# Macaron layer: ternary half-step FFNs around rotary block-causal attention

A Trainium2 kernel in raw Bass, and a series of changes to it. Each change is traced through the code, then its result is given.

The kernel runs once per batch entry inside a `Fori` on every engine: a half-step ternary FFN, rotary attention over 16 heads in four groups, and a second half-step FFN. The attention part is a Python-unrolled loop of `LAST_STEP` steps, and each engine issues its share of projections, row maxima, scores, exponentials and context sums at a fixed lag from the step on `pe`. Projection n = 4g + m ends at step 12n + 5 in PSUM bank 7 (`pp`), is rotated into `t1`, split into fp16 high and low parts in `rhl`, and sent through the DRAM buffer `spread` into one of three `qst`/`kst` sets. The same bank holds the transposed row maxima, copied to `mrows`, and later some output products. Semaphores alone order the engines, and nearly every wait inside the `Fori` counts from a per-batch base such as `b * 16`.

## The inputs

The reference program's inputs, by name, type and shape:

~~~text
L0_attn_x: float32 [2, 1024, 512]
L0_attn_w_q: float32 [512, 512]
L0_attn_w_k: float32 [512, 512]
L0_attn_w_v: float32 [512, 512]
L0_attn_w_o: float32 [512, 512]
L0_ffn_weight: float32 [512, 512]
L0_ffn_bias: float32 [512]
L0_ffn_ln_gamma: float32 [512]
L0_ffn_ln_beta: float32 [512]
~~~

## The kernel

This version passes the check below.

~~~python
from contextlib import ExitStack
import concourse.bass as bass
from concourse import mybir
F32 = mybir.dt.float32
F16 = mybir.dt.float16
ALU = mybir.AluOpType
ACT = mybir.ActivationFunctionType
AX = mybir.AxisListType
BATCH, T, C, HEADS = 2, 1024, 512, 16
D = C // HEADS
P = 128
TILES = T // P
CC = C // P
HALF = 512
BLOCKS = T // HALF
GH = P // D
GROUPS = HEADS // GH
SETS = 3
LN_EPS = 1e-5
Q_EPS = 1e-5
W_SCALE = 64.0
QK_SCALE = 16.0
CTX_SCALE = 16.0
EXP_SCALE = float(D) ** -0.5 / (QK_SCALE * QK_SCALE)
MAX_SCALE = 2048.0
MASK_ROW = 3 * D
MAX_ROW = MASK_ROW + TILES
ROWS_A = MAX_ROW
ROWS_B = MAX_ROW + 2
STEPS = 48
A_START, B_START = 6, 18
SUM_LAG, PV_LAG = 6, 8
P_PLACES = 3
A_ORDER = [(i, half) for i in range(TILES) for half in range(i // 4 + 1)]
A_UNITS = len(A_ORDER)
B_ORDER = [(half, j) for half in range(BLOCKS) for j in range(4 * half + 4)]
LAST_STEP = STEPS * (GROUPS + 2) + B_START + PV_LAG + 2
O_START = STEPS * (GROUPS + 1) + B_START + 28
DVE_LINKS = 3 * TILES + 2 * HEADS
def macaron(nc, x, w_q, w_k, w_v, w_o, w_f, bias, gamma, beta, cos_t, sin_t, ident_in, ident16_in,
            q_rows, k_rows, spread, out):
    ctx = ExitStack()
    with ctx:
        def sb(name, shape, dt):
            return ctx.enter_context(nc.sbuf_tensor(name, shape, dt))
        def sem(name):
            return ctx.enter_context(nc.semaphore(name))
        xs = sb("xs", [P, TILES, C], F32)
        xh = sb("xh", [P, CC, T], F16)
        xl = sb("xl", [P, CC, T], F16)
        vs = sb("vs", [P, TILES, C], F32)
        ch = sb("ch", [P, GROUPS, T], F16)
        cl = sb("cl", [P, GROUPS, T], F16)
        wh = sb("wh", [P, 4, CC, C], F16)
        wl = sb("wl", [P, 4, CC, C], F16)
        wt = sb("wt", [P, CC, C], F16)
        cos_s = sb("cos_s", [P, T], F32)
        sin_s = sb("sin_s", [P, T], F32)
        qst = sb("qst", [P, SETS, GH, T], F16)
        kst = sb("kst", [P, SETS, GH, T], F16)
        rhl = sb("rhl", [P, 2, 2, HALF], F16)
        t1 = sb("t1", [P, 2, HALF], F32)
        big = sb("big", [P, 32 * 256], F32)
        y = big[:, 0:4096].rearrange("p (b t c) -> p b t c", b=2, t=4)
        f = big[:, 4096:8192].rearrange("p (b c n) -> p b c n", b=BLOCKS, c=CC)
        probs = big[:, 0:6144].rearrange("p (s h n) -> p s h n", s=P_PLACES, h=GH)
        rot = big[:, 6144:7168].rearrange("p (s n) -> p s n", s=2)
        rec = big[:, 7168:7680]
        cf = big[:, 7680:8192]
        fh, fl = xh, xl
        stage = [xs[:, 4:8, :],
                 qst[:, 0, :, :].rearrange("p h t -> p (h t)").bitcast(F32).rearrange("p (a b) -> p a b", a=4),
                 ch[:, :, :].rearrange("p g t -> p (g t)").bitcast(F32).rearrange("p (a b) -> p a b", a=4),
                 cl[:, :, :].rearrange("p g t -> p (g t)").bitcast(F32).rearrange("p (a b) -> p a b", a=4)]
        wf_s = xs[:, 0:4, :]
        wtg = xl[:, 0:2, :].rearrange("p a t -> p (a t)").rearrange("p (a b) -> p a b", a=4)
        biasb = sb("biasb", [P, C], F32)
        ident = sb("ident", [P, P], F32)
        ident16 = sb("ident16", [P, P], F16)
        ones = sb("ones", [P, P], F32)
        gam = sb("gam", [P, CC], F32)
        bet = sb("bet", [P, CC], F32)
        sums = sb("sums", [P, 4], F32)
        stats = sb("stats", [P, TILES, 6], F32)
        mv = sb("mv", [P, TILES, 2], F32)
        var_e = sb("var_e", [P, TILES], F32)
        half_neg = sb("half_neg", [P, TILES], F32)
        rstd = sb("rstd", [P, TILES], F32)
        rmax = sb("rmax", [P, HEADS * A_UNITS], F32)
        mparts = sb("mparts", [P, 2, 2, TILES], F16)
        mrows = sb("mrows", [2 * TILES, 2, P], F16)
        hold = sb("hold", [P, 6], F32)
        bank = [ctx.enter_context(nc.psum_tensor(f"bank{i}", [P, HALF], F32)) for i in range(8)]
        pa = bank[0:3]
        pb = bank[3:5]
        acc = bank[5]
        psum = bank[6]
        pp = bank[7]
        tr = [t[:, :] for t in bank[0:4]]
        pf = [bank[4], bank[6]]
        pv = [bank[5], bank[6]]
        pw = [bank[7], bank[2]] * 2 + [bank[7], bank[5]] * 2
        s_const = sem("s_const")
        s_bias = sem("s_bias")
        s_w = [sem(f"s_w{i}") for i in range(5)]
        s_rows = sem("s_rows")
        s_pool0 = sem("s_pool0")
        s_abs = sem("s_abs")
        s_tot = sem("s_tot")
        s_tern = sem("s_tern")
        s_wh = sem("s_wh")
        s_wl = sem("s_wl")
        s_x = [sem(f"s_x{i}") for i in range(BLOCKS)]
        s_link = sem("s_link")
        s_aggr = sem("s_aggr")
        s_var = sem("s_var")
        s_rstd = sem("s_rstd")
        s_y = sem("s_y")
        s_xb = sem("s_xb")
        s_ytr = sem("s_ytr")
        s_f = sem("s_f")
        s_fl = sem("s_fl")
        s_ffn = sem("s_ffn")
        s_xup = sem("s_xup")
        s_xtr = sem("s_xtr")
        s_xh = sem("s_xh")
        s_xl = sem("s_xl")
        s_v = sem("s_v")
        s_vs = sem("s_vs")
        s_proj = sem("s_proj")
        s_rot = sem("s_rot")
        s_spread = [sem(f"s_spread{i}") for i in range(2)]
        s_rope = sem("s_rope")
        s_rh = sem("s_rh")
        s_rl = sem("s_rl")
        s_stack = [sem(f"s_stack{i}") for i in range(4)]
        s_qa = sem("s_qa")
        s_max = sem("s_max")
        s_mp = sem("s_mp")
        s_mtr = sem("s_mtr")
        s_mrows = sem("s_mrows")
        s_mdma = [sem(f"s_mdma{i}") for i in range(GH)]
        s_qb = sem("s_qb")
        s_eb = sem("s_eb")
        s_sum = sem("s_sum")
        s_pv = sem("s_pv")
        s_ln = sem("s_ln")
        s_rec = sem("s_rec")
        s_cf = sem("s_cf")
        s_ch = sem("s_ch")
        s_cl = sem("s_cl")
        s_o = sem("s_o")
        s_oup = sem("s_oup")
        s_out = sem("s_out")
        STORED = 16 * TILES
        block = ctx.enter_context(nc.Block())
        def proj_unit(k, lag=0):
            g, r = divmod(k - lag, STEPS)
            if 0 <= g < GROUPS and r % A_UNITS < 6:
                return g, r // A_UNITS, r % A_UNITS
        def proj_after(k, lag):
            u = proj_unit(k, lag)
            return u[:2] if u and u[2] == 5 else None
        def v_unit(k, lag=0):
            g, r = divmod(k - lag, STEPS)
            if 0 <= g < BLOCKS and r % A_UNITS >= 6:
                return 4 * g + r // A_UNITS, r % A_UNITS - 6
        def o_unit(k, lag=0):
            r, i = divmod(k - lag - O_START, 6)
            if 0 <= r < 4:
                return r, i
        def a_unit(k):
            g, r = divmod(k - A_START, STEPS)
            if 1 <= g <= GROUPS:
                return g - 1, r // A_UNITS, *A_ORDER[r % A_UNITS]
        def max_head(k, lag):
            t = a_unit(k - lag)
            return t[:2] if t and t[2:] == A_ORDER[-1] else None
        def b_unit(k):
            g, r = divmod(k - B_START, STEPS)
            if 2 <= g < GROUPS + 2:
                half, j = B_ORDER[r // GH]
                q0 = max(half * HALF, j * P)
                return g - 2, r // GH, r % GH, half, j, q0, (half + 1) * HALF - q0
        def pv_step(k, lag):
            t = b_unit(k - lag)
            return (t[0], t[1], *t[3:]) if t and t[2] == 0 else None
        def ctx_half(k, lag=1):
            s = pv_step(k - lag, PV_LAG)
            return (s[0], s[2]) if s and s[3] == 4 * s[2] + 3 else None
        @block.sync
        def _(sp):
            sp.dma_start(wf_s, w_f.rearrange("(a p) o -> p a o", p=P)).then_inc(s_w[4], 16)
            sp.sem_inc(s_o, 1)
            sp.sem_inc(s_out, 16)
            with sp.Fori(0, BATCH) as b:
                sp.wait_ge(s_o, b * TILES + 1)
                for bl in range(BLOCKS):
                    sp.dma_start(vs[:, 4 * bl:4 * bl + 4, :],
                                 x[bass.ds(b, 1), bl * HALF:(bl + 1) * HALF, :].rearrange("b (t p) c -> p (b t) c", p=P)
                                 ).then_inc(s_x[bl], 16)
                for k in range(LAST_STEP):
                    if u := proj_after(k, 6):
                        g, m = u
                        n = 4 * g + m
                        sp.wait_ge(s_rl, b * 16 + n + 1)
                        if n >= 2:
                            g2, m2 = divmod(n - 2, 4)
                            sp.wait_ge(s_stack[m2], (b * GROUPS + g2 + 1) * 16)
                        low, again = (slice(0, 3, 2), 1) if m % 2 else (slice(0, 2), 2)
                        sp.dma_start(spread[n % 2, low].rearrange("a p t -> p a t"), rhl[:, n % 2, :, :]
                                     ).then_inc(s_spread[n % 2], 16)
                        sp.dma_start(spread[n % 2, again], rhl[:, n % 2, 0, :]).then_inc(s_spread[n % 2], 16)
                    if u := proj_after(k, 9):
                        g, m = u
                        n = 4 * g + m
                        dst, cols = (kst if m % 2 else qst), slice(m // 2 * HALF, (m // 2 + 1) * HALF)
                        sp.wait_ge(s_spread[n % 2], (b * 8 + n // 2 + 1) * 32)
                        if g >= SETS:
                            sp.wait_ge(s_qb, b * STEPS * GROUPS + STEPS * (g - SETS + 1))
                        sp.dma_start(dst[0:MASK_ROW, g % SETS, :, cols],
                                     spread[n % 2].rearrange("a (d h) t -> (a d) h t", h=GH)).then_inc(s_stack[m], 16)
                    if e := max_head(k, 6):
                        g, h = e
                        n = GH * g + h
                        sp.wait_ge(s_mrows, b * 16 + n + 1)
                        sp.dma_start(qst[MAX_ROW:ROWS_B, g % SETS, h, :], mrows[:, n % 2, :]).then_inc(s_mdma[h], 16)
        @block.gpsimd
        def _(pool):
            pool.memset(ones[:, :], 1.0).then_inc(s_pool0, 1)
            pool.memset(half_neg[:, :], -0.5).then_inc(s_pool0, 1)
            pool.wait_ge(s_pool0, 2)
            pool.wait_ge(s_bias, 16)
            pool.tensor_scalar(biasb[:, :], biasb[:, :], 0.5, None, ALU.mult).then_inc(s_pool0, 1)
            pool.wait_ge(s_pool0, 3)
            with pool.Fori(0, BATCH) as b:
                def rstd_of(bl, i):
                    cols = slice(4 * bl, 4 * bl + 4)
                    pool.wait_ge(s_var, b * 6 + i + 1)
                    pool.tensor_tensor(rstd[:, cols], var_e[:, cols], half_neg[:, cols], ALU.pow).then_inc(s_rstd, 1)
                def add_bias(bl, n, rows):
                    pool.wait_ge(s_y, b * 24 + n)
                    for r in range(4 * bl, 4 * bl + 4):
                        pool.tensor_tensor(xs[:, r, :], rows[:, r, :], biasb[:, :], ALU.add).then_inc(s_xb, 1)
                rstd_of(0, 0)
                rstd_of(1, 1)
                pool.wait_ge(s_out, b * STORED + 16)
                add_bias(0, 4, vs)
                add_bias(1, 8, vs)
                rstd_of(0, 2)
                rstd_of(1, 3)
                for k in range(LAST_STEP):
                    if u := proj_after(k, 2):
                        n = 4 * u[0] + u[1]
                        pool.wait_ge(s_rot, b * 16 + n + 1)
                        pool.tensor_tensor(t1[:, n % 2, :], t1[:, n % 2, :], rot[:, n % 2, :], ALU.add).then_inc(s_rope, 1)
                    if u := proj_after(k, 5):
                        n = 4 * u[0] + u[1]
                        pool.wait_ge(s_rh, b * 16 + n + 1)
                        pool.tensor_tensor(rhl[:, n % 2, 1, :], t1[:, n % 2, :], rhl[:, n % 2, 0, :], ALU.subtract
                                           ).then_inc(s_rl, 1)
                    if c := ctx_half(k, 5):
                        g, half = c
                        cols = slice(half * HALF, (half + 1) * HALF)
                        pool.wait_ge(s_ch, b * 8 + 2 * g + half + 1)
                        pool.tensor_tensor(cl[:, g, cols], cf, ch[:, g, cols], ALU.subtract).then_inc(s_cl, 1)
                for bl in range(BLOCKS):
                    rstd_of(bl, 4 + bl)
                    add_bias(bl, 20 + 4 * bl, xs)
                pool.wait_ge(s_xup, b * 16 + 16)
        @block.scalar
        def _(act):
            nc.scalar.preload_act_table_set("natural_log_exp_and_others")
            for i, w in enumerate((w_q, w_k, w_v, w_o)):
                act.dma_start(stage[i], w.rearrange("(a p) o -> p a o", p=P)).then_inc(s_w[i], 16)
            act.dma_start(biasb[:, :], bias.broadcast_to([P, C])).then_inc(s_bias, 16)
            act.dma_start(ident[:, :], ident_in).then_inc(s_const, 16)
            act.dma_start(ident16[:, :], ident16_in).then_inc(s_const, 16)
            act.dma_start(gam[:, :], gamma).then_inc(s_const, 16)
            act.dma_start(bet[:, :], beta).then_inc(s_const, 16)
            act.dma_start(cos_s[:, :], cos_t).then_inc(s_const, 16)
            act.dma_start(sin_s[:, :], sin_t).then_inc(s_const, 16)
            for i in range(4):
                act.wait_ge(s_w[i], 16)
                nc.scalar.activation(wh[:, i, :, :], stage[i], ACT.Copy, scale=W_SCALE).then_inc(s_wh, 1)
            act.wait_ge(s_wl, 2)
            for stack, first, last, rows in ((qst, MASK_ROW, MAX_ROW, q_rows), (kst, MASK_ROW, ROWS_B, k_rows)):
                act.dma_start(stack[first:last, :, :, :].rearrange("r s h t -> r (s h) t"),
                              rows.rearrange("r (a t) -> r a t", a=1).broadcast_to([last - first, SETS * GH, T])
                              ).then_inc(s_rows, 16)
            with act.Fori(0, BATCH) as b:
                def scale_shift(n_t):
                    bl = n_t // CC % 2
                    cols = slice(bl * HALF, (bl + 1) * HALF)
                    for cc in range(CC):
                        act.wait_ge(s_ytr, b * 16 + n_t + cc + 1)
                        nc.scalar.activation(fh[:, cc, cols], tr[cc], ACT.Identity, bias=bet[:, cc:cc + 1],
                                             scale=gam[:, cc:cc + 1])
                        nc.scalar.activation(f[:, bl, cc, :], tr[cc], ACT.Identity, bias=bet[:, cc:cc + 1],
                                             scale=gam[:, cc:cc + 1]).then_inc(s_f, 1)
                def x_high(bl):
                    for cc in range(CC):
                        act.wait_ge(s_xtr, b * 8 + CC * bl + cc + 1)
                        nc.scalar.activation(xh[:, cc, bl * HALF:(bl + 1) * HALF], tr[cc], ACT.Copy).then_inc(s_xh, 1)
                act.wait_ge(s_const, 16 * 6)
                scale_shift(0)
                scale_shift(CC)
                x_high(0)
                x_high(1)
                for k in range(LAST_STEP):
                    if (v := v_unit(k, 1)) and v[1] == 5:
                        r = v[0]
                        act.wait_ge(s_v, b * TILES + r + 1)
                        nc.scalar.activation(vs[:, r, :], pv[r % 2][:, :], ACT.Copy, scale=1.0 / W_SCALE).then_inc(s_vs, 1)
                    if t := b_unit(k):
                        g, st, h, half, j, q0, n = t
                        u = STEPS * g + GH * st + h
                        act.wait_ge(s_qb, b * 192 + u + 1)
                        if 12 * g + st >= P_PLACES:
                            act.wait_ge(s_pv, b * 48 + 12 * g + st + 1 - P_PLACES)
                        nc.scalar.activation(probs[:, st % P_PLACES, h, 0:n], pb[u % 2][:, 0:n], ACT.Exp,
                                             scale=EXP_SCALE).then_inc(s_eb, 1)
                    if u := proj_after(k, 4):
                        n = 4 * u[0] + u[1]
                        act.wait_ge(s_rope, b * 16 + n + 1)
                        if n >= 2:
                            act.wait_ge(s_spread[n % 2], (b * 8 + n // 2) * 32)
                        nc.scalar.activation(rhl[:, n % 2, 0, :], t1[:, n % 2, :], ACT.Copy).then_inc(s_rh, 1)
                    if c := ctx_half(k, 0):
                        n = 2 * c[0] + c[1]
                        act.wait_ge(s_sum, b * 48 + 12 * c[0] + 4 + 8 * c[1])
                        if n:
                            act.wait_ge(s_cf, b * 8 + n)
                        nc.scalar.activation(rec, psum[:, :], ACT.Ln).then_inc(s_ln, 1)
                        act.wait_ge(s_ln, b * 8 + n + 1)
                        nc.scalar.activation(rec, rec, ACT.Exp, scale=-1.0).then_inc(s_rec, 1)
                    if c := ctx_half(k, 4):
                        g, half = c
                        act.wait_ge(s_cf, b * 8 + 2 * g + half + 1)
                        nc.scalar.activation(ch[:, g, half * HALF:(half + 1) * HALF], cf, ACT.Copy).then_inc(s_ch, 1)
                scale_shift(2 * CC)
                scale_shift(3 * CC)
                for r in range(TILES):
                    act.wait_ge(s_xup, b * 16 + TILES + r + 1)
                    act.dma_start(out[bass.ds(b, 1), r * P:(r + 1) * P, :].rearrange("b p c -> p (b c)"), xs[:, r, :]).then_inc(s_out, 16)
            act.wait_ge(s_out, BATCH * STORED + 16)
        @block.vector
        def _(dve):
            dve.wait_ge(s_w[4], 16)
            nc.vector.tensor_reduce(sums[:, 0:1], wf_s, AX.XY, ALU.add, apply_absolute_value=True).then_inc(s_abs, 1)
            dve.wait_ge(s_tot, 1)
            nc.vector.tensor_scalar(sums[:, 1:2], pp[:, 0:1], 1.0 / (C * C), Q_EPS, ALU.mult, ALU.add).then_inc(s_abs, 1)
            dve.wait_ge(s_abs, 2)
            nc.vector.tensor_scalar(sums[:, 2:3], sums[:, 1:2], 0.5, None, ALU.mult).then_inc(s_abs, 1)
            nc.vector.tensor_scalar(sums[:, 3:4], sums[:, 1:2], -0.5, None, ALU.mult).then_inc(s_abs, 1)
            dve.wait_ge(s_abs, 4)
            nc.vector.tensor_scalar(wtg, wf_s, sums[:, 2:3], None, ALU.is_gt).then_inc(s_abs, 1)
            dve.wait_ge(s_abs, 5)
            nc.vector.scalar_tensor_tensor(wt[:, :, :], wf_s, sums[:, 3:4], wtg, ALU.is_lt, ALU.subtract).then_inc(s_tern, 1)
            for i in range(4):
                dve.wait_ge(s_wh, i + 1)
                nc.vector.scalar_tensor_tensor(wl[:, i, :, :], stage[i], W_SCALE, wh[:, i, :, :],
                                               ALU.mult, ALU.subtract).then_inc(s_wl, 1)
            with dve.Fori(0, BATCH) as b:
                links = [0]
                def link(ins):
                    links[0] += 1
                    ins.then_inc(s_link, 1)
                    dve.wait_ge(s_link, b * DVE_LINKS + links[0])
                def statistics(bl, n, mul, add, rows=xs):
                    for r in range(4 * bl, 4 * bl + 4):
                        last = nc.vector.bn_stats(stats[:, r, :], rows[:, r, :])
                        last = last.then_inc(s_link, 1)
                        links[0] += 1
                    dve.wait_ge(s_link, b * DVE_LINKS + links[0])
                    nc.vector.memset(hold[:, n - 1:n], 0.0)
                    for r in range(4 * bl, 4 * bl + 4):
                        nc.vector.bn_aggr(mv[:, r, :], stats[:, r, :]).then_inc(s_aggr, 1)
                    dve.wait_ge(s_aggr, b * 24 + 4 * n)
                    cols = slice(4 * bl, 4 * bl + 4)
                    nc.vector.tensor_scalar(var_e[:, cols], mv[:, cols, 1], mul, add, ALU.mult, ALU.add).then_inc(s_var, 1)
                def normalize(bl, n, n_tr, rows=xs):
                    dve.wait_ge(s_rstd, b * 6 + n)
                    if n_tr:
                        dve.wait_ge(*n_tr)
                    for r in range(4 * bl, 4 * bl + 4):
                        nc.vector.tensor_scalar(y[:, bl, r % 4, :], rows[:, r, :], mv[:, r, 0:1], rstd[:, r:r + 1],
                                                ALU.subtract, ALU.mult).then_inc(s_y, 1)
                def f_low(n):
                    bl = n // CC % 2
                    cols = slice(bl * HALF, (bl + 1) * HALF)
                    for cc in range(CC):
                        dve.wait_ge(s_f, b * 16 + n + cc + 1)
                        nc.vector.tensor_tensor(fl[:, cc, cols], f[:, bl, cc, :], fh[:, cc, cols], ALU.subtract
                                                ).then_inc(s_fl, 1)
                def ffn_update(bl, n):
                    for i, r in enumerate(range(4 * bl, 4 * bl + 4)):
                        dve.wait_ge(s_ffn, b * 16 + n + i + 1)
                        dve.wait_ge(s_xb, b * 16 + n + i + 1)
                        nc.vector.scalar_tensor_tensor(xs[:, r, :], pf[r % 2][:, :], -0.5, xs[:, r, :],
                                                       ALU.mult, ALU.add).then_inc(s_xup, 1)
                def attention_update(r):
                    dve.wait_ge(s_o, b * TILES + r + 2)
                    nc.vector.scalar_tensor_tensor(xs[:, r, :], pw[r][:, :], 1.0 / (CTX_SCALE * W_SCALE),
                                                   xs[:, r, :], ALU.mult, ALU.add).then_inc(s_oup, 1)
                TWICE = (1 + LN_EPS, LN_EPS * LN_EPS)
                for bl in range(BLOCKS):
                    dve.wait_ge(s_x[bl], b * 16 + 16)
                    statistics(bl, 1 + bl, *TWICE, vs)
                for bl in range(BLOCKS):
                    normalize(bl, 1 + bl, None, vs)
                for bl in range(BLOCKS):
                    f_low(4 * bl)
                for bl in range(BLOCKS):
                    ffn_update(bl, 4 * bl)
                    dve.wait_ge(s_xup, b * 16 + 4 * bl + 4)
                    statistics(bl, 3 + bl, 1.0, LN_EPS)
                for bl in range(BLOCKS):
                    normalize(bl, 3 + bl, (s_ytr, b * 16 + 4 * bl + 4))
                for bl in range(BLOCKS):
                    for cc in range(CC):
                        n = CC * bl + cc
                        dve.wait_ge(s_xh, b * 8 + n + 1)
                        cols = slice(bl * HALF, (bl + 1) * HALF)
                        nc.vector.tensor_tensor(xl[:, cc, cols], tr[cc], xh[:, cc, cols], ALU.subtract).then_inc(s_xl, 1)
                for k in range(LAST_STEP):
                    if t := a_unit(k):
                        g, h, i, half = t
                        u = STEPS * g + k - A_START - STEPS * (g + 1)
                        at = A_UNITS * (GH * g + h) + i + 4 * half
                        dve.wait_ge(s_qa, b * 192 + u + 1)
                        n = min(HALF, (i + 1) * P - half * HALF)
                        nc.vector.tensor_reduce(rmax[:, at:at + 1], pa[u % 3][:, 0:n], AX.X, ALU.max,
                                                negate=True).then_inc(s_max, 1)
                    if u := proj_after(k, 1):
                        n = 4 * u[0] + u[1]
                        cols = slice(u[1] // 2 * HALF, (u[1] // 2 + 1) * HALF)
                        dve.wait_ge(s_proj, b * 16 + n + 1)
                        if n >= 2:
                            dve.wait_ge(s_rl, b * 16 + n - 1)
                        nc.vector.tensor_tensor(t1[:, n % 2, :], pp[:, :], cos_s[:, cols], ALU.mult)
                        H2 = P // 2
                        nc.vector.tensor_tensor(rot[0:H2, n % 2, :], pp[H2:P, :], sin_s[H2:P, cols], ALU.mult)
                        nc.vector.tensor_tensor(rot[H2:P, n % 2, :], pp[0:H2, :], sin_s[0:H2, cols], ALU.mult
                                                ).then_inc(s_rot, 1)
                    if (o := o_unit(k, 1)) and o[1] == 5:
                        attention_update(o[0])
                    if e := max_head(k, 1):
                        n = GH * e[0] + e[1]
                        s, at = n % 2, A_UNITS * n
                        dve.wait_ge(s_max, b * 192 + A_UNITS * (n + 1))
                        if n >= 2:
                            dve.wait_ge(s_mtr, b * 16 + n - 1)
                        link(nc.vector.tensor_tensor(rmax[:, at + 4:at + 8], rmax[:, at + 4:at + 8],
                                                     rmax[:, at + 8:at + 12], ALU.min))
                        link(nc.vector.tensor_scalar(mparts[:, s, 0, :], rmax[:, at:at + 8], 1.0 / MAX_SCALE, None, ALU.mult))
                        nc.vector.scalar_tensor_tensor(mparts[:, s, 1, :], rmax[:, at:at + 8], 1.0 / MAX_SCALE,
                                                       mparts[:, s, 0, :], ALU.mult, ALU.subtract).then_inc(s_mp, 1)
                    if e := max_head(k, 5):
                        n = GH * e[0] + e[1]
                        dve.wait_ge(s_mtr, b * 16 + n + 1)
                        if n >= 2:
                            g2, h2 = divmod(n - 2, GH)
                            dve.wait_ge(s_mdma[h2], (b * GROUPS + g2 + 1) * 16)
                        nc.vector.tensor_copy(mrows[:, n % 2, :], pp[0:2 * TILES, 0:P // 2].bitcast(F16)).then_inc(s_mrows, 1)
                    if c := ctx_half(k, 2):
                        n = 2 * c[0] + c[1]
                        dve.wait_ge(s_rec, b * 8 + n + 1)
                        dve.wait_ge(s_pv, b * 48 + 12 * c[0] + 4 + 8 * c[1])
                        if n:
                            dve.wait_ge(s_cl, b * 8 + n)
                        nc.vector.scalar_tensor_tensor(cf, acc[:, :], CTX_SCALE, rec, ALU.mult, ALU.mult).then_inc(s_cf, 1)
                dve.wait_ge(s_oup, b * TILES + 4)
                statistics(0, 5, *TWICE)
                normalize(0, 5, None)
                attention_update(4)
                attention_update(5)
                attention_update(6)
                f_low(8)
                attention_update(7)
                dve.wait_ge(s_oup, b * TILES + TILES)
                statistics(1, 6, *TWICE)
                normalize(1, 6, None)
                ffn_update(0, 8)
                f_low(12)
                ffn_update(1, 12)
                assert links[0] == DVE_LINKS, links
        @block.tensor
        def _(pe):
            pe.wait_ge(s_pool0, 1)
            pe.wait_ge(s_abs, 1)
            nc.tensor.matmul(pp[:, 0:1], ones[:, :], sums[:, 0:1], start=True, stop=True).then_inc(s_tot, 1)
            pe.wait_ge(s_const, 16 * 6)
            pe.wait_ge(s_tern, 1)
            pe.wait_ge(s_wl, 4)
            pe.wait_ge(s_rows, 32)
            with pe.Fori(0, BATCH) as b:
                def y_chunks(bl, s_done):
                    for cc in range(CC):
                        for r in range(4):
                            last = nc.tensor.transpose(tr[cc][:, r * P:(r + 1) * P], y[:, bl, r, cc * P:(cc + 1) * P],
                                                       ident[:, :])
                        last.then_inc(s_done, 1)
                def ffn_products(bl, n):
                    pe.wait_ge(s_fl, b * 16 + n + CC)
                    for i in range(4):
                        if n + i >= 2:
                            pe.wait_ge(s_xup, b * 16 + n + i - 1)
                        for a, part in enumerate((fh, fl)):
                            for cc in range(CC):
                                last = nc.tensor.matmul(pf[i % 2][:, :], part[:, cc, (4 * bl + i) * P:(4 * bl + i + 1) * P], wt[:, cc, :],
                                                        start=(a == 0 and cc == 0), stop=(a == 1 and cc == CC - 1))
                        last.then_inc(s_ffn, 1)
                def output_products(r, ns):
                    for n in ns:
                        a, g = divmod(n, GROUPS)
                        last = nc.tensor.matmul(pw[r][:, :], (ch, cl)[PASSES[a][0]][:, g, r * P:(r + 1) * P],
                                                (wh, wl)[PASSES[a][1]][:, 3, g, :], start=(n == 0), stop=(n == 3 * GROUPS - 1))
                    if ns[-1] == 3 * GROUPS - 1:
                        last.then_inc(s_o, 1)
                PASSES = [(0, 0), (1, 0), (0, 1)]
                pe.wait_ge(s_y, b * 24 + 4)
                y_chunks(0, s_ytr)
                pe.wait_ge(s_y, b * 24 + 8)
                pe.wait_ge(s_f, b * 16 + 4)
                y_chunks(1, s_ytr)
                ffn_products(0, 0)
                ffn_products(1, 4)
                for bl in range(BLOCKS):
                    pe.wait_ge(s_y, b * 24 + 12 + 4 * bl)
                    if bl:
                        pe.wait_ge(s_xl, b * 8 + 4)
                    else:
                        pe.wait_ge(s_f, b * 16 + 8)
                    y_chunks(bl, s_xtr)
                xp, wp = (xh, xl), (wh, wl)
                evacuated = 0
                transposed = 0
                for k in range(LAST_STEP):
                    if t := b_unit(k):
                        g, st, h, half, j, q0, n = t
                        u = STEPS * g + GH * st + h
                        if st == 0:
                            pe.wait_ge(s_mdma[h], (b * GROUPS + g + 1) * 16)
                        if u >= 2:
                            pe.wait_ge(s_eb, b * 192 + u - 1)
                        nc.tensor.matmul(pb[u % 2][:, 0:n], kst[0:ROWS_B, g % SETS, h, j * P:(j + 1) * P],
                                         qst[0:ROWS_B, g % SETS, h, q0:q0 + n], start=True, stop=True).then_inc(s_qb, 1)
                    if t := a_unit(k):
                        g, h, i, half = t
                        u = STEPS * g + k - A_START - STEPS * (g + 1)
                        if h == 0:
                            for m in range(2 + 2 * (i // 4)):
                                pe.wait_ge(s_stack[m], (b * GROUPS + g + 1) * 16)
                        if u >= 3:
                            pe.wait_ge(s_max, b * 192 + u - 2)
                        n = min(HALF, (i + 1) * P - half * HALF)
                        nc.tensor.matmul(pa[u % 3][:, 0:n], qst[0:ROWS_A, g % SETS, h, i * P:(i + 1) * P],
                                         kst[0:ROWS_A, g % SETS, h, half * HALF:half * HALF + n],
                                         start=True, stop=True).then_inc(s_qa, 1)
                    if u := proj_unit(k):
                        g, m, i = u
                        if i == 0:
                            if g == 0:
                                pe.wait_ge(s_xl, b * 8 + 4 * (m // 2) + 4)
                            if evacuated:
                                pe.wait_ge(s_rot, b * 16 + evacuated)
                            if transposed:
                                pe.wait_ge(s_mrows, b * 16 + transposed)
                        for n in (2 * i, 2 * i + 1):
                            a, cc = divmod(n, CC)
                            xw, ww = PASSES[a]
                            last = nc.tensor.matmul(pp[:, :], wp[ww][:, m % 2, cc, g * P:(g + 1) * P],
                                                    xp[xw][:, cc, m // 2 * HALF:(m // 2 + 1) * HALF],
                                                    start=(n == 0), stop=(n == 3 * CC - 1))
                        if i == 5:
                            last.then_inc(s_proj, 1)
                            evacuated += 1
                    if o := o_unit(k):
                        r, i = o
                        if i == 0 and r == 0:
                            pe.wait_ge(s_mrows, b * 16 + 16)
                            pe.wait_ge(s_max, b * 192 + 192)
                            pe.wait_ge(s_cl, b * 8 + 7)
                        if i == 0 and r >= 2:
                            pe.wait_ge(s_oup, b * TILES + r - 1)
                        output_products(r, (2 * i, 2 * i + 1))
                    if v := v_unit(k):
                        r, i = v
                        if i == 0:
                            if r == 0:
                                pe.wait_ge(s_xup, b * 16 + 8)
                            if r >= 2:
                                pe.wait_ge(s_vs, b * TILES + r - 1)
                            if r >= 4:
                                pe.wait_ge(s_xl, b * 8 + 8)
                        for n in (2 * i, 2 * i + 1):
                            a, cc = divmod(n, CC)
                            last = nc.tensor.matmul(pv[r % 2][:, :], xp[PASSES[a][0]][:, cc, r * P:(r + 1) * P],
                                                    wp[PASSES[a][1]][:, 2, cc, :], start=(n == 0), stop=(n == 3 * CC - 1))
                        if i == 5:
                            last.then_inc(s_v, 1)
                    if e := max_head(k, 4):
                        n = GH * e[0] + e[1]
                        if evacuated:
                            pe.wait_ge(s_rot, b * 16 + evacuated)
                        pe.wait_ge(s_mp, b * 16 + n + 1)
                        if transposed:
                            pe.wait_ge(s_mrows, b * 16 + transposed)
                        nc.tensor.transpose(pp[0:2 * TILES, 0:P // 2].bitcast(F16),
                                            mparts[:, n % 2, :, :].rearrange("p a t -> p (a t)"),
                                            ident16[:, :]).then_inc(s_mtr, 1)
                        transposed += 1
                    if t := pv_step(k, SUM_LAG):
                        g, st, half, j, q0, n = t
                        pe.wait_ge(s_eb, b * 192 + STEPS * g + GH * (st + 1))
                        if st == 0 and g == 0:
                            pe.wait_ge(s_vs, b * TILES + TILES)
                        if j == 0 and (g or half):
                            pe.wait_ge(s_ln, b * 8 + 2 * g + half)
                        for h in range(GH):
                            last = nc.tensor.matmul(psum[h * D:(h + 1) * D, q0 - half * HALF:HALF], ones[:, 0:D],
                                                    probs[:, st % P_PLACES, h, 0:n], start=(j == 0), stop=(j == 4 * half + 3),
                                                    skip_group_check=True)
                        last.then_inc(s_sum, 1)
                    if t := pv_step(k, PV_LAG):
                        g, st, half, j, q0, n = t
                        if j == 0 and (g or half):
                            pe.wait_ge(s_cf, b * 8 + 2 * g + half)
                        for h in range(GH):
                            last = nc.tensor.matmul(acc[h * D:(h + 1) * D, q0 - half * HALF:HALF],
                                                    vs[:, j, (GH * g + h) * D:(GH * g + h + 1) * D],
                                                    probs[:, st % P_PLACES, h, 0:n], start=(j == 0), stop=(j == 4 * half + 3),
                                                    skip_group_check=True)
                        last.then_inc(s_pv, 1)
                pe.wait_ge(s_cl, b * 8 + 8)
                for r in range(4, TILES):
                    pe.wait_ge(s_oup, b * TILES + r - 1)
                    output_products(r, range(3 * GROUPS))
                    if r == 5:
                        pe.wait_ge(s_y, b * 24 + 20)
                        y_chunks(0, s_ytr)
                ffn_products(0, 8)
                pe.wait_ge(s_y, b * 24 + 24)
                pe.wait_ge(s_f, b * 16 + 12)
                y_chunks(1, s_ytr)
                ffn_products(1, 12)
                pe.wait_ge(s_xup, b * 16 + 16)
_INS = ["L0_attn_x", "L0_attn_w_q", "L0_attn_w_k", "L0_attn_w_v", "L0_attn_w_o", "L0_ffn_weight",
        "L0_ffn_bias", "L0_ffn_ln_gamma", "L0_ffn_ln_beta"]
def _constants():
    import numpy as np
    inv = (np.float32(1.0) / np.power(np.float32(10000.0), np.arange(0, D, 2, dtype=np.float32) / np.float32(D))).astype(np.float32)
    freqs = np.outer(np.arange(T, dtype=np.float32), inv).astype(np.float32)
    unit = QK_SCALE / W_SCALE
    pair = np.arange(P) % (P // 2) // GH
    cos = (np.cos(freqs).astype(np.float32)[:, pair].T * np.float32(unit)).astype(np.float32)
    sign = np.where(np.arange(P) < P // 2, 1.0, -1.0).astype(np.float32)[:, None]
    sin = (np.sin(freqs).astype(np.float32)[:, pair].T * sign * np.float32(unit)).astype(np.float32)
    tok = np.arange(T)
    own = np.arange(TILES)[:, None] == tok[None, :] // P
    late = (tok % P >= 64)[None, :]
    q_rows = np.where(own & ~late, 32768.0, 0.0).astype(np.float16)
    k_rows = np.concatenate([np.where(own & late, -32768.0, 0.0), np.full((2, T), MAX_SCALE)]).astype(np.float16)
    return {"cos_t": np.ascontiguousarray(cos), "sin_t": np.ascontiguousarray(sin),
            "ident": np.eye(P, dtype=np.float32), "ident16": np.eye(P, dtype=np.float16),
            "q_rows": q_rows, "k_rows": k_rows}
def _by_halves(w):
    return w.reshape(GROUPS, GH, 2, D // 2, C).transpose(0, 2, 3, 1, 4).reshape(C, C)
def kernel(**inputs):
    import numpy as _np
    import concourse.bacc as _bacc
    from concourse import mybir as _mybir
    from concourse.bass_utils import run_bass_kernel_spmd as _run
    nc = _bacc.Bacc("TRN2", target_bir_lowering=False, num_devices=1)
    nc.disable_value_cache = True
    arrays, args = {}, []
    named = [(n, _np.asarray(inputs[n])) for n in _INS]
    named = [(n, _by_halves(a) if n[-3:] in ("w_q", "w_k") else a) for n, a in named]
    named = [(n, _np.ascontiguousarray(a.T if "_w" in n else a.reshape(CC, P).T if "_ln_" in n else a.reshape(1, C)
                                       if "_bias" in n else a)) for n, a in named] + list(_constants().items())
    for name, a in named:
        arrays[f"in_{name}_dram"] = a
        args.append(nc.dram_tensor(f"in_{name}_dram", a.shape, _mybir.dt.from_np(a.dtype), kind="ExternalInput").ap())
    out = nc.dram_tensor("out_0_dram", (BATCH, T, C), F32, kind="ExternalOutput").ap()
    spread = nc.dram_tensor("spread", (2, 3, P, HALF), F16, kind="Internal").ap()
    macaron(nc, *args, spread, out)
    r = _run(nc, [arrays], core_ids=[0])
    return r.results[0]["out_0_dram"]
~~~

## The check

Each version is built for the chip and then run in the instruction-level simulator with its race detector on. The run must end, and the outputs must be finite and agree with the reference within bounds. A version can fail by a data race (a PSUM bank conflict among them), a semaphore race, a deadlock, NaN or inf, wrong values, a read of memory that it has not written, or a refusal by the build. The simulator fills memory that was never written with NaN and refuses most reads of bytes that still belong to an earlier tile.

## Change 1, to the kernel above

~~~diff
--- before.py
+++ after.py
@@ -29,7 +29,7 @@
 ROWS_B = MAX_ROW + 2
 STEPS = 48
 A_START, B_START = 6, 18
-SUM_LAG, PV_LAG = 6, 8
+SUM_LAG, PV_LAG = 5, 7
 P_PLACES = 3
 A_ORDER = [(i, half) for i in range(TILES) for half in range(i // 4 + 1)]
 A_UNITS = len(A_ORDER)
@@ -128,7 +128,9 @@
         s_v = sem("s_v")
         s_vs = sem("s_vs")
         s_proj = sem("s_proj")
+        s_cos = sem("s_cos")
         s_rot = sem("s_rot")
+        s_sin = sem("s_sin")
         s_spread = [sem(f"s_spread{i}") for i in range(2)]
         s_rope = sem("s_rope")
         s_rh = sem("s_rh")
@@ -252,7 +254,11 @@
                 for k in range(LAST_STEP):
                     if u := proj_after(k, 2):
                         n = 4 * u[0] + u[1]
+                        cols = slice(u[1] // 2 * HALF, (u[1] // 2 + 1) * HALF)
                         pool.wait_ge(s_rot, b * 16 + n + 1)
+                        pool.tensor_tensor(rot[:, n % 2, :], rot[:, n % 2, :], sin_s[:, cols], ALU.mult).then_inc(s_sin, 1)
+                        pool.wait_ge(s_cos, b * 16 + n + 1)
+                        pool.wait_ge(s_sin, b * 16 + n + 1)
                         pool.tensor_tensor(t1[:, n % 2, :], t1[:, n % 2, :], rot[:, n % 2, :], ALU.add).then_inc(s_rope, 1)
                     if u := proj_after(k, 5):
                         n = 4 * u[0] + u[1]
@@ -320,6 +326,21 @@
                             act.wait_ge(s_pv, b * 48 + 12 * g + st + 1 - P_PLACES)
                         nc.scalar.activation(probs[:, st % P_PLACES, h, 0:n], pb[u % 2][:, 0:n], ACT.Exp,
                                              scale=EXP_SCALE).then_inc(s_eb, 1)
+                    if e := max_head(k, 5):
+                        n = GH * e[0] + e[1]
+                        act.wait_ge(s_mtr, b * 16 + n + 1)
+                        if n >= 2:
+                            g2, h2 = divmod(n - 2, GH)
+                            act.wait_ge(s_mdma[h2], (b * GROUPS + g2 + 1) * 16)
+                        nc.scalar.activation(mrows[:, n % 2, :], pp[0:2 * TILES, 0:P // 2].bitcast(F16), ACT.Copy).then_inc(s_mrows, 1)
+                    if u := proj_after(k, 1):
+                        n = 4 * u[0] + u[1]
+                        act.wait_ge(s_proj, b * 16 + n + 1)
+                        if n >= 2:
+                            act.wait_ge(s_rope, b * 16 + n - 1)
+                        H2 = P // 2
+                        nc.scalar.activation(rot[0:H2, n % 2, :], pp[H2:P, :], ACT.Copy)
+                        nc.scalar.activation(rot[H2:P, n % 2, :], pp[0:H2, :], ACT.Copy).then_inc(s_rot, 1)
                     if u := proj_after(k, 4):
                         n = 4 * u[0] + u[1]
                         act.wait_ge(s_rope, b * 16 + n + 1)
@@ -435,14 +456,10 @@
                     if u := proj_after(k, 1):
                         n = 4 * u[0] + u[1]
                         cols = slice(u[1] // 2 * HALF, (u[1] // 2 + 1) * HALF)
-                        dve.wait_ge(s_proj, b * 16 + n + 1)
+                        dve.wait_ge(s_rot, b * 16 + n + 1)
                         if n >= 2:
                             dve.wait_ge(s_rl, b * 16 + n - 1)
-                        nc.vector.tensor_tensor(t1[:, n % 2, :], pp[:, :], cos_s[:, cols], ALU.mult)
-                        H2 = P // 2
-                        nc.vector.tensor_tensor(rot[0:H2, n % 2, :], pp[H2:P, :], sin_s[H2:P, cols], ALU.mult)
-                        nc.vector.tensor_tensor(rot[H2:P, n % 2, :], pp[0:H2, :], sin_s[0:H2, cols], ALU.mult
-                                                ).then_inc(s_rot, 1)
+                        nc.vector.tensor_tensor(t1[:, n % 2, :], pp[:, :], cos_s[:, cols], ALU.mult).then_inc(s_cos, 1)
                     if (o := o_unit(k, 1)) and o[1] == 5:
                         attention_update(o[0])
                     if e := max_head(k, 1):
@@ -456,13 +473,6 @@
                         link(nc.vector.tensor_scalar(mparts[:, s, 0, :], rmax[:, at:at + 8], 1.0 / MAX_SCALE, None, ALU.mult))
                         nc.vector.scalar_tensor_tensor(mparts[:, s, 1, :], rmax[:, at:at + 8], 1.0 / MAX_SCALE,
                                                        mparts[:, s, 0, :], ALU.mult, ALU.subtract).then_inc(s_mp, 1)
-                    if e := max_head(k, 5):
-                        n = GH * e[0] + e[1]
-                        dve.wait_ge(s_mtr, b * 16 + n + 1)
-                        if n >= 2:
-                            g2, h2 = divmod(n - 2, GH)
-                            dve.wait_ge(s_mdma[h2], (b * GROUPS + g2 + 1) * 16)
-                        nc.vector.tensor_copy(mrows[:, n % 2, :], pp[0:2 * TILES, 0:P // 2].bitcast(F16)).then_inc(s_mrows, 1)
                     if c := ctx_half(k, 2):
                         n = 2 * c[0] + c[1]
                         dve.wait_ge(s_rec, b * 8 + n + 1)
@@ -564,6 +574,7 @@
                             if g == 0:
                                 pe.wait_ge(s_xl, b * 8 + 4 * (m // 2) + 4)
                             if evacuated:
+                                pe.wait_ge(s_cos, b * 16 + evacuated)
                                 pe.wait_ge(s_rot, b * 16 + evacuated)
                             if transposed:
                                 pe.wait_ge(s_mrows, b * 16 + transposed)
@@ -603,6 +614,7 @@
                     if e := max_head(k, 4):
                         n = GH * e[0] + e[1]
                         if evacuated:
+                            pe.wait_ge(s_cos, b * 16 + evacuated)
                             pe.wait_ge(s_rot, b * 16 + evacuated)
                         pe.wait_ge(s_mp, b * 16 + n + 1)
                         if transposed:
@@ -655,7 +667,7 @@
     unit = QK_SCALE / W_SCALE
     pair = np.arange(P) % (P // 2) // GH
     cos = (np.cos(freqs).astype(np.float32)[:, pair].T * np.float32(unit)).astype(np.float32)
-    sign = np.where(np.arange(P) < P // 2, 1.0, -1.0).astype(np.float32)[:, None]
+    sign = np.where(np.arange(P) < P // 2, -1.0, 1.0).astype(np.float32)[:, None]
     sin = (np.sin(freqs).astype(np.float32)[:, pair].T * sign * np.float32(unit)).astype(np.float32)
     tok = np.arange(T)
     own = np.arange(TILES)[:, None] == tok[None, :] // P
~~~

The rotated-half reads of `pp` and the `mrows` copy move to `act`, the `sin_s` multiply to `pool` with `sign` swapped, and `SUM_LAG` and `PV_LAG` drop by one. Two things are to be checked: whether `act` and `dve` read `pp` at separate times, both before `pe` rewrites it, and whether each `rot` row meets the `sin_s` row with its sign.

`act` copies `pp[H2:P, :]` and then `pp[0:H2, :]` after `act.wait_ge(s_proj, b * 16 + n + 1)`, and the second copy increments `s_rot`. The Trainium skill's PSUM page calls ScalarE's queue strict FIFO, so count n + 1 covers both. In the step loop `dve` reads `pp` for the cosine only after `dve.wait_ge(s_rot, b * 16 + n + 1)` and then raises `s_cos`. `pe` waits for both semaphores at `evacuated` before a projection or a transpose. The `mrows` copy on `act` waits for `s_mtr`, and `pe` waits for `s_mrows` before writing again. Bank 7 has one user at a time.

Row p < 64 of `rot` holds `pp` row p + 64, and `pool` multiplies it by `sin_s` row p, now signed -1; rows from 64 up hold row p - 64 and get +1. `pair` repeats every 64 rows, so magnitudes match and the products stay -x2·sin and +x1·sin. `s_rot`, `s_sin` and `s_cos` precede the sum.

At lags 5 and 7 the last `cl` step is 302 + 7 + 5 = 314, inside `LAST_STEP` = 315.

Verdict: it passes the check.

Result: the version passed the check.

## Change 2, on top of change 1

~~~diff
--- before.py
+++ after.py
@@ -202,7 +202,7 @@
                                  x[bass.ds(b, 1), bl * HALF:(bl + 1) * HALF, :].rearrange("b (t p) c -> p (b t) c", p=P)
                                  ).then_inc(s_x[bl], 16)
                 for k in range(LAST_STEP):
-                    if u := proj_after(k, 6):
+                    if u := proj_after(k, 8):
                         g, m = u
                         n = 4 * g + m
                         sp.wait_ge(s_rl, b * 16 + n + 1)
@@ -213,7 +213,7 @@
                         sp.dma_start(spread[n % 2, low].rearrange("a p t -> p a t"), rhl[:, n % 2, :, :]
                                      ).then_inc(s_spread[n % 2], 16)
                         sp.dma_start(spread[n % 2, again], rhl[:, n % 2, 0, :]).then_inc(s_spread[n % 2], 16)
-                    if u := proj_after(k, 9):
+                    if u := proj_after(k, 11):
                         g, m = u
                         n = 4 * g + m
                         dst, cols = (kst if m % 2 else qst), slice(m // 2 * HALF, (m // 2 + 1) * HALF)
@@ -260,7 +260,7 @@
                         pool.wait_ge(s_cos, b * 16 + n + 1)
                         pool.wait_ge(s_sin, b * 16 + n + 1)
                         pool.tensor_tensor(t1[:, n % 2, :], t1[:, n % 2, :], rot[:, n % 2, :], ALU.add).then_inc(s_rope, 1)
-                    if u := proj_after(k, 5):
+                    if u := proj_after(k, 7):
                         n = 4 * u[0] + u[1]
                         pool.wait_ge(s_rh, b * 16 + n + 1)
                         pool.tensor_tensor(rhl[:, n % 2, 1, :], t1[:, n % 2, :], rhl[:, n % 2, 0, :], ALU.subtract
@@ -341,7 +341,7 @@
                         H2 = P // 2
                         nc.scalar.activation(rot[0:H2, n % 2, :], pp[H2:P, :], ACT.Copy)
                         nc.scalar.activation(rot[H2:P, n % 2, :], pp[0:H2, :], ACT.Copy).then_inc(s_rot, 1)
-                    if u := proj_after(k, 4):
+                    if u := proj_after(k, 5):
                         n = 4 * u[0] + u[1]
                         act.wait_ge(s_rope, b * 16 + n + 1)
                         if n >= 2:
@@ -456,7 +456,7 @@
                     if u := proj_after(k, 1):
                         n = 4 * u[0] + u[1]
                         cols = slice(u[1] // 2 * HALF, (u[1] // 2 + 1) * HALF)
-                        dve.wait_ge(s_rot, b * 16 + n + 1)
+                        dve.wait_ge(s_proj, b * 16 + n + 1)
                         if n >= 2:
                             dve.wait_ge(s_rl, b * 16 + n - 1)
                         nc.vector.tensor_tensor(t1[:, n % 2, :], pp[:, :], cos_s[:, cols], ALU.mult).then_inc(s_cos, 1)
~~~

The cosine multiply on `dve` now waits on `s_proj` instead of `s_rot`, and the later rotary steps on `act`, `pool` and `sp` run at larger lags. Two things are to be checked: whether the `dve` and `act` reads of `pp` are kept from touching its bank together, and whether every wait at the new lags is met by work its producer can reach.

`pe` raises `s_proj` once when projection n is complete in `pp`, which is bank 7. `act` waits `s_proj` at `b * 16 + n + 1` and copies `pp[H2:P, :]`, partitions 64-127. `dve` now waits for the same count and reads `pp[:, :]`, partitions 0-127. For n = 0 neither engine has another wait: `s_rope` and `s_rl` are consulted only when n >= 2, and then they count projection n - 2. `s_rot` no longer reaches `dve`, and `s_cos` is awaited only by `pool` and `pe`.

So one increment releases both engines into bank 7, and the quadrants from partition 64 up are read by both with no order between them. The Trainium skill's PSUM page counts a ScalarE read against a VectorE read of one bank and quadrant as a collision, which returns wrong data.

The new lags are reachable: for projection n, `pool` adds at step 12n + 7, `act` rounds at 12n + 10, `pool` subtracts at 12n + 12, and `sp` transfers at 12n + 13 and 12n + 16, each after its producer. The unordered reads of `pp` are a data race.

Verdict: it fails with a data race.

Result: the version failed with a data race.

~~~text
PsumBankConflict: PSUM bank conflict (core 0): Activation READ(bank7) and the earlier DVE READ(bank7) both use PSUM bank 7, partitions 64-95, and nothing orders them: the earlier instruction is DVE instruction #91 and engine Activation is only synchronized with DVE instructions through #86. Two engines may not access one 2048-byte PSUM bank within the same 32-partition quadrant at the same time, reads included and whether or not their bytes overlap (here partitions 0-127 on DVE and 64-127 on Activation): the bank is one single-ported RAM per partition and the hardware does not arbitrate. On trn2 the NEFF runs to completion and NRT reports TRAINIUM_NC_ERROR_TYPE_PSUM_COLLISION (NRT_EXEC_COMPLETED_WITH_ERR, code 1004), a colliding read can return corrupted data and a colliding Activation or DVE write is mostly dropped; measured for every pairing of a PE write, an Activation read or write and a DVE read or write in one block, clean across quadrants and across banks. Order the two with a semaphore wait, or put them on different banks. (neuron-cc's scheduler fences such pairs, in a pass concourse does not run; Tile serializes the accesses to each PSUM bank.)
[cut]
~~~

## Change 3, on top of change 1

~~~diff
--- before.py
+++ after.py
@@ -202,7 +202,7 @@
                                  x[bass.ds(b, 1), bl * HALF:(bl + 1) * HALF, :].rearrange("b (t p) c -> p (b t) c", p=P)
                                  ).then_inc(s_x[bl], 16)
                 for k in range(LAST_STEP):
-                    if u := proj_after(k, 6):
+                    if u := proj_after(k, 8):
                         g, m = u
                         n = 4 * g + m
                         sp.wait_ge(s_rl, b * 16 + n + 1)
@@ -213,7 +213,7 @@
                         sp.dma_start(spread[n % 2, low].rearrange("a p t -> p a t"), rhl[:, n % 2, :, :]
                                      ).then_inc(s_spread[n % 2], 16)
                         sp.dma_start(spread[n % 2, again], rhl[:, n % 2, 0, :]).then_inc(s_spread[n % 2], 16)
-                    if u := proj_after(k, 9):
+                    if u := proj_after(k, 11):
                         g, m = u
                         n = 4 * g + m
                         dst, cols = (kst if m % 2 else qst), slice(m // 2 * HALF, (m // 2 + 1) * HALF)
@@ -222,7 +222,7 @@
                             sp.wait_ge(s_qb, b * STEPS * GROUPS + STEPS * (g - SETS + 1))
                         sp.dma_start(dst[0:MASK_ROW, g % SETS, :, cols],
                                      spread[n % 2].rearrange("a (d h) t -> (a d) h t", h=GH)).then_inc(s_stack[m], 16)
-                    if e := max_head(k, 6):
+                    if e := max_head(k, 7):
                         g, h = e
                         n = GH * g + h
                         sp.wait_ge(s_mrows, b * 16 + n + 1)
@@ -260,7 +260,7 @@
                         pool.wait_ge(s_cos, b * 16 + n + 1)
                         pool.wait_ge(s_sin, b * 16 + n + 1)
                         pool.tensor_tensor(t1[:, n % 2, :], t1[:, n % 2, :], rot[:, n % 2, :], ALU.add).then_inc(s_rope, 1)
-                    if u := proj_after(k, 5):
+                    if u := proj_after(k, 7):
                         n = 4 * u[0] + u[1]
                         pool.wait_ge(s_rh, b * 16 + n + 1)
                         pool.tensor_tensor(rhl[:, n % 2, 1, :], t1[:, n % 2, :], rhl[:, n % 2, 0, :], ALU.subtract
@@ -326,7 +326,7 @@
                             act.wait_ge(s_pv, b * 48 + 12 * g + st + 1 - P_PLACES)
                         nc.scalar.activation(probs[:, st % P_PLACES, h, 0:n], pb[u % 2][:, 0:n], ACT.Exp,
                                              scale=EXP_SCALE).then_inc(s_eb, 1)
-                    if e := max_head(k, 5):
+                    if e := max_head(k, 6):
                         n = GH * e[0] + e[1]
                         act.wait_ge(s_mtr, b * 16 + n + 1)
                         if n >= 2:
@@ -341,7 +341,7 @@
                         H2 = P // 2
                         nc.scalar.activation(rot[0:H2, n % 2, :], pp[H2:P, :], ACT.Copy)
                         nc.scalar.activation(rot[H2:P, n % 2, :], pp[0:H2, :], ACT.Copy).then_inc(s_rot, 1)
-                    if u := proj_after(k, 4):
+                    if u := proj_after(k, 5):
                         n = 4 * u[0] + u[1]
                         act.wait_ge(s_rope, b * 16 + n + 1)
                         if n >= 2:
@@ -575,7 +575,6 @@
                                 pe.wait_ge(s_xl, b * 8 + 4 * (m // 2) + 4)
                             if evacuated:
                                 pe.wait_ge(s_cos, b * 16 + evacuated)
-                                pe.wait_ge(s_rot, b * 16 + evacuated)
                             if transposed:
                                 pe.wait_ge(s_mrows, b * 16 + transposed)
                         for n in (2 * i, 2 * i + 1):
@@ -611,11 +610,10 @@
                                                     wp[PASSES[a][1]][:, 2, cc, :], start=(n == 0), stop=(n == 3 * CC - 1))
                         if i == 5:
                             last.then_inc(s_v, 1)
-                    if e := max_head(k, 4):
+                    if e := max_head(k, 5):
                         n = GH * e[0] + e[1]
                         if evacuated:
                             pe.wait_ge(s_cos, b * 16 + evacuated)
-                            pe.wait_ge(s_rot, b * 16 + evacuated)
                         pe.wait_ge(s_mp, b * 16 + n + 1)
                         if transposed:
                             pe.wait_ge(s_mrows, b * 16 + transposed)
~~~

`pe` drops its `s_rot` waits and keeps those on `s_cos`, while the rotary tail and the `mparts` transpose, `mrows` copy and store move to later steps. Two things are to be checked: whether `s_cos` alone implies that both `act` reads of `pp` have ended, and whether the transpose and `mrows` copy still finish with `pp` before the next projection without a circular wait.

`dve` begins its cosine multiply with `dve.wait_ge(s_rot, b * 16 + n + 1)`, and that multiply raises `s_cos`. `s_rot` reaches n + 1 on the second of the two `pp` copies on `act`, whose queue the Trainium skill's PSUM page calls strict FIFO, so the first copy has ended as well. `s_cos` at `b * 16 + evacuated` therefore covers the `dve` read and both `act` reads. The projection and the transpose on `pe` both keep that wait.

Modulo 12, the cosine and `s_mp` work sits at step 6, the transpose now at 10, the `mrows` copy at 11, and the next projection opens at 12. The copy needs `s_mtr` from step 10 and, for n >= 2, the `s_mdma` store of head n - 2. Nearest ahead of it on `act` stand the exponential of step 11, fed by `pe` at step 11, and the rounding copy at 10, fed by `pool` at 7. None of these, and no work of an earlier step, lies behind the `s_mrows` wait `pe` makes at step 12, so no circle closes, and that wait keeps the projection off `pp` until the copy ends.

Verdict: it passes the check.

Result: the version passed the check.

## Change 4, on top of change 3

~~~diff
--- before.py
+++ after.py
@@ -202,7 +202,7 @@
                                  x[bass.ds(b, 1), bl * HALF:(bl + 1) * HALF, :].rearrange("b (t p) c -> p (b t) c", p=P)
                                  ).then_inc(s_x[bl], 16)
                 for k in range(LAST_STEP):
-                    if u := proj_after(k, 8):
+                    if u := proj_after(k, 7):
                         g, m = u
                         n = 4 * g + m
                         sp.wait_ge(s_rl, b * 16 + n + 1)
@@ -213,7 +213,7 @@
                         sp.dma_start(spread[n % 2, low].rearrange("a p t -> p a t"), rhl[:, n % 2, :, :]
                                      ).then_inc(s_spread[n % 2], 16)
                         sp.dma_start(spread[n % 2, again], rhl[:, n % 2, 0, :]).then_inc(s_spread[n % 2], 16)
-                    if u := proj_after(k, 11):
+                    if u := proj_after(k, 10):
                         g, m = u
                         n = 4 * g + m
                         dst, cols = (kst if m % 2 else qst), slice(m // 2 * HALF, (m // 2 + 1) * HALF)
@@ -260,7 +260,7 @@
                         pool.wait_ge(s_cos, b * 16 + n + 1)
                         pool.wait_ge(s_sin, b * 16 + n + 1)
                         pool.tensor_tensor(t1[:, n % 2, :], t1[:, n % 2, :], rot[:, n % 2, :], ALU.add).then_inc(s_rope, 1)
-                    if u := proj_after(k, 7):
+                    if u := proj_after(k, 6):
                         n = 4 * u[0] + u[1]
                         pool.wait_ge(s_rh, b * 16 + n + 1)
                         pool.tensor_tensor(rhl[:, n % 2, 1, :], t1[:, n % 2, :], rhl[:, n % 2, 0, :], ALU.subtract
@@ -575,6 +575,7 @@
                                 pe.wait_ge(s_xl, b * 8 + 4 * (m // 2) + 4)
                             if evacuated:
                                 pe.wait_ge(s_cos, b * 16 + evacuated)
+                                pe.wait_ge(s_rot, b * 16 + evacuated)
                             if transposed:
                                 pe.wait_ge(s_mrows, b * 16 + transposed)
                         for n in (2 * i, 2 * i + 1):
@@ -614,6 +615,7 @@
                         n = GH * e[0] + e[1]
                         if evacuated:
                             pe.wait_ge(s_cos, b * 16 + evacuated)
+                            pe.wait_ge(s_rot, b * 16 + evacuated)
                         pe.wait_ge(s_mp, b * 16 + n + 1)
                         if transposed:
                             pe.wait_ge(s_mrows, b * 16 + transposed)
~~~

The `pool` subtraction and both `sp` transfers of the rotary tail run one step earlier, and `pe` again waits on `s_rot` beside `s_cos`. Two things are to be checked: whether `s_rh`, `s_rl` and `s_spread` still order every use of `rhl` and `spread` at the new lags, and whether the `s_rot` counts `pe` awaits are reachable by `act` without a cycle.

For projection n, `act` writes `rhl[:, n % 2, 0, :]` at step 12n + 10, `pool` writes part 1 at 12n + 11 after `s_rh` >= n + 1, and `sp` sends both to `spread[n % 2]` at 12n + 12 after `s_rl` >= n + 1. Two transfers add 32 to `s_spread[n % 2]`. The stack transfer at 12n + 15 waits for `(b * 8 + n // 2 + 1) * 32`, so both have landed. Before `act` reuses the `rhl` slot it waits for n // 2 full pairs, and before `sp` overwrites the `spread` slot it waits for `s_stack[m2]` of projection n - 2. Within a batch every slot reuse stands behind a count, for `pool` through `s_rh`, and each producer stands at an earlier step.

`s_rot` rises once per projection, 16 per batch, at step 12n + 6 on `act`. That copy needs `s_proj` n + 1, already raised by `pe`, and for n >= 2 `s_rope` n - 1, the `pool` sum of projection n - 2. `pe` asks for `evacuated`, the projections already issued, at steps 12n + 10 and 12n + 12. `dve` itself awaits the same `s_rot` count before raising `s_cos`, so the added waits close no cycle.

Verdict: it passes the check.

Result: the version passed the check.

## Change 5, on top of change 1

~~~diff
--- before.py
+++ after.py
@@ -202,7 +202,7 @@
                                  x[bass.ds(b, 1), bl * HALF:(bl + 1) * HALF, :].rearrange("b (t p) c -> p (b t) c", p=P)
                                  ).then_inc(s_x[bl], 16)
                 for k in range(LAST_STEP):
-                    if u := proj_after(k, 6):
+                    if u := proj_after(k, 7):
                         g, m = u
                         n = 4 * g + m
                         sp.wait_ge(s_rl, b * 16 + n + 1)
@@ -213,7 +213,7 @@
                         sp.dma_start(spread[n % 2, low].rearrange("a p t -> p a t"), rhl[:, n % 2, :, :]
                                      ).then_inc(s_spread[n % 2], 16)
                         sp.dma_start(spread[n % 2, again], rhl[:, n % 2, 0, :]).then_inc(s_spread[n % 2], 16)
-                    if u := proj_after(k, 9):
+                    if u := proj_after(k, 10):
                         g, m = u
                         n = 4 * g + m
                         dst, cols = (kst if m % 2 else qst), slice(m // 2 * HALF, (m // 2 + 1) * HALF)
@@ -260,7 +260,7 @@
                         pool.wait_ge(s_cos, b * 16 + n + 1)
                         pool.wait_ge(s_sin, b * 16 + n + 1)
                         pool.tensor_tensor(t1[:, n % 2, :], t1[:, n % 2, :], rot[:, n % 2, :], ALU.add).then_inc(s_rope, 1)
-                    if u := proj_after(k, 5):
+                    if u := proj_after(k, 6):
                         n = 4 * u[0] + u[1]
                         pool.wait_ge(s_rh, b * 16 + n + 1)
                         pool.tensor_tensor(rhl[:, n % 2, 1, :], t1[:, n % 2, :], rhl[:, n % 2, 0, :], ALU.subtract
@@ -341,7 +341,7 @@
                         H2 = P // 2
                         nc.scalar.activation(rot[0:H2, n % 2, :], pp[H2:P, :], ACT.Copy)
                         nc.scalar.activation(rot[H2:P, n % 2, :], pp[0:H2, :], ACT.Copy).then_inc(s_rot, 1)
-                    if u := proj_after(k, 4):
+                    if u := proj_after(k, 5):
                         n = 4 * u[0] + u[1]
                         act.wait_ge(s_rope, b * 16 + n + 1)
                         if n >= 2:
@@ -473,6 +473,13 @@
                         link(nc.vector.tensor_scalar(mparts[:, s, 0, :], rmax[:, at:at + 8], 1.0 / MAX_SCALE, None, ALU.mult))
                         nc.vector.scalar_tensor_tensor(mparts[:, s, 1, :], rmax[:, at:at + 8], 1.0 / MAX_SCALE,
                                                        mparts[:, s, 0, :], ALU.mult, ALU.subtract).then_inc(s_mp, 1)
+                    if e := max_head(k, 5):
+                        n = GH * e[0] + e[1]
+                        dve.wait_ge(s_mtr, b * 16 + n + 1)
+                        if n >= 2:
+                            g2, h2 = divmod(n - 2, GH)
+                            dve.wait_ge(s_mdma[h2], (b * GROUPS + g2 + 1) * 16)
+                        nc.vector.tensor_copy(mrows[:, n % 2, :], pp[0:2 * TILES, 0:P // 2].bitcast(F16)).then_inc(s_mrows, 1)
                     if c := ctx_half(k, 2):
                         n = 2 * c[0] + c[1]
                         dve.wait_ge(s_rec, b * 8 + n + 1)
@@ -575,7 +582,6 @@
                                 pe.wait_ge(s_xl, b * 8 + 4 * (m // 2) + 4)
                             if evacuated:
                                 pe.wait_ge(s_cos, b * 16 + evacuated)
-                                pe.wait_ge(s_rot, b * 16 + evacuated)
                             if transposed:
                                 pe.wait_ge(s_mrows, b * 16 + transposed)
                         for n in (2 * i, 2 * i + 1):
@@ -615,7 +621,6 @@
                         n = GH * e[0] + e[1]
                         if evacuated:
                             pe.wait_ge(s_cos, b * 16 + evacuated)
-                            pe.wait_ge(s_rot, b * 16 + evacuated)
                         pe.wait_ge(s_mp, b * 16 + n + 1)
                         if transposed:
                             pe.wait_ge(s_mrows, b * 16 + transposed)
~~~

`dve` gains an `mrows` copy that increments `s_mrows`, the `act` copy staying in place; `pe` drops its `s_rot` waits and the rotary tail runs one step later. Two things are to be checked: whether each awaited `s_mrows` count implies that all copies for that head have finished, and whether `s_cos` alone implies that the `act` reads of `pp` have ended.

One transpose per head raises `s_mtr` once, and now `act` and `dve` both wait for n + 1 and both increment `s_mrows`. That is two per head and 32 per batch, while `sp` waits for `b * 16 + n + 1` and `pe` for `b * 16 + transposed`. For head 0 a count of 1 comes from either copy, so the wait does not imply that both are done.

An earlier fault lies in the copies themselves. At lag 5 both read `pp[0:2 * TILES, 0:P // 2]`, bank 7, partitions 0-15. For n = 0 neither has a wait beyond `s_mtr`, so no line orders the `dve` read against the `act` read. The Trainium skill's PSUM page makes two engines reading one bank and quadrant at once a collision. Both also write the same `mrows` slot, but the source read comes before the write, and before `sp` or `pe` can use the count.

`s_cos` still implies the rotary reads on `act` are over, because `dve` awaits `s_rot` n + 1 first. The unordered `mrows` copies are the data race.

Verdict: it fails with a data race.

Result: the version failed with a data race.

~~~text
PsumBankConflict: PSUM bank conflict (core 0): DVE READ(bank7) and the earlier Activation READ(bank7) both use PSUM bank 7, partitions 0-31, and nothing orders them: the earlier instruction is Activation instruction #64 and engine DVE is only synchronized with Activation instructions through #63. Two engines may not access one 2048-byte PSUM bank within the same 32-partition quadrant at the same time, reads included and whether or not their bytes overlap (here partitions 0-15 on Activation and 0-15 on DVE): the bank is one single-ported RAM per partition and the hardware does not arbitrate. On trn2 the NEFF runs to completion and NRT reports TRAINIUM_NC_ERROR_TYPE_PSUM_COLLISION (NRT_EXEC_COMPLETED_WITH_ERR, code 1004), a colliding read can return corrupted data and a colliding Activation or DVE write is mostly dropped; measured for every pairing of a PE write, an Activation read or write and a DVE read or write in one block, clean across quadrants and across banks. Order the two with a semaphore wait, or put them on different banks. (neuron-cc's scheduler fences such pairs, in a pass concourse does not run; Tile serializes the accesses to each PSUM bank.)
[cut]
~~~

## Change 6, on top of change 3

~~~diff
--- before.py
+++ after.py
@@ -202,7 +202,7 @@
                                  x[bass.ds(b, 1), bl * HALF:(bl + 1) * HALF, :].rearrange("b (t p) c -> p (b t) c", p=P)
                                  ).then_inc(s_x[bl], 16)
                 for k in range(LAST_STEP):
-                    if u := proj_after(k, 8):
+                    if u := proj_after(k, 7):
                         g, m = u
                         n = 4 * g + m
                         sp.wait_ge(s_rl, b * 16 + n + 1)
@@ -213,7 +213,7 @@
                         sp.dma_start(spread[n % 2, low].rearrange("a p t -> p a t"), rhl[:, n % 2, :, :]
                                      ).then_inc(s_spread[n % 2], 16)
                         sp.dma_start(spread[n % 2, again], rhl[:, n % 2, 0, :]).then_inc(s_spread[n % 2], 16)
-                    if u := proj_after(k, 11):
+                    if u := proj_after(k, 10):
                         g, m = u
                         n = 4 * g + m
                         dst, cols = (kst if m % 2 else qst), slice(m // 2 * HALF, (m // 2 + 1) * HALF)
@@ -260,7 +260,7 @@
                         pool.wait_ge(s_cos, b * 16 + n + 1)
                         pool.wait_ge(s_sin, b * 16 + n + 1)
                         pool.tensor_tensor(t1[:, n % 2, :], t1[:, n % 2, :], rot[:, n % 2, :], ALU.add).then_inc(s_rope, 1)
-                    if u := proj_after(k, 7):
+                    if u := proj_after(k, 6):
                         n = 4 * u[0] + u[1]
                         pool.wait_ge(s_rh, b * 16 + n + 1)
                         pool.tensor_tensor(rhl[:, n % 2, 1, :], t1[:, n % 2, :], rhl[:, n % 2, 0, :], ALU.subtract
@@ -610,10 +610,10 @@
                                                     wp[PASSES[a][1]][:, 2, cc, :], start=(n == 0), stop=(n == 3 * CC - 1))
                         if i == 5:
                             last.then_inc(s_v, 1)
-                    if e := max_head(k, 5):
+                    if e := max_head(k, 4):
                         n = GH * e[0] + e[1]
                         if evacuated:
-                            pe.wait_ge(s_cos, b * 16 + evacuated)
+                            pe.wait_ge(s_rot, b * 16 + evacuated)
                         pe.wait_ge(s_mp, b * 16 + n + 1)
                         if transposed:
                             pe.wait_ge(s_mrows, b * 16 + transposed)
@@ -665,7 +665,7 @@
     unit = QK_SCALE / W_SCALE
     pair = np.arange(P) % (P // 2) // GH
     cos = (np.cos(freqs).astype(np.float32)[:, pair].T * np.float32(unit)).astype(np.float32)
-    sign = np.where(np.arange(P) < P // 2, -1.0, 1.0).astype(np.float32)[:, None]
+    sign = np.where(np.arange(P) < P // 2, 1.0, -1.0).astype(np.float32)[:, None]
     sin = (np.sin(freqs).astype(np.float32)[:, pair].T * sign * np.float32(unit)).astype(np.float32)
     tok = np.arange(T)
     own = np.arange(TILES)[:, None] == tok[None, :] // P
~~~

The `pool` subtraction, `sp` transfers and `pe` transpose run one step earlier, the transpose waits on `s_rot` instead of `s_cos`, and the two values in `sign` are exchanged. Two things are to be checked: whether the cosine read of `pp` on `dve` has ended before the transpose writes there, and whether each `rot` row is multiplied by `sin_s` of the sign the rotation needs.

The transpose for head n stands on `pe` at step 12n + 69 and waits for `s_rot` at `evacuated` and `s_mp` n + 1. On `dve`, `s_mp` is raised at step 12n + 66 by the last instruction of the `mparts` chain, and the cosine read of projection n + 5, which exists for n up to 10, stands earlier in that same step. The Trainium skill's PSUM page calls VectorE's queue strict FIFO, so `s_mp` covers that read, and `s_rot` covers those of `act`. `pp` is free when the transpose writes.

`act` places `pp` row p + 64 in `rot` row p for p < 64, and row p - 64 in the rest. `pool` multiplies by `sin_s[:, cols]` at the same row, with no shift. `sign` is now +1 for p < 64 and -1 above. The sum becomes x1·cos + x2·sin in the first half and x2·cos - x1·sin in the second, where the base kernel gives x1·cos - x2·sin and x2·cos + x1·sin.

Queries and keys both turn by the negative angle, so a score depends on the position difference with its sign reversed. Equal positions keep their score, other pairs in general do not, and the attention output has wrong values.

Verdict: it gives wrong values.

Result: the version gave wrong values.

~~~text
output 0 (2, 1024, 512): relative error 9.703e-01 (under 2e-2 is asked for); farthest at (0, 677, 332): -63.55606460571289 for 30.549728393554688
~~~
